# A change to a kernel

A Trainium2 kernel in raw Bass. Each change is traced through the code before it is run; then its result is given, and at the end why.

## The inputs

The reference program's inputs, by name, type and shape:

~~~text
x: float32 [1, 2048, 256]
ctx_2048: float32 [1, 1601, 512]
mask_S_fk1: float32 [2048]
mask_S_fk0: float32 [2048]
L0_xattn_Wq: float32 [256, 1024]
L0_xattn_Wk: float32 [512, 1024]
L0_xattn_Wv: float32 [512, 1024]
L0_xattn_Wo: float32 [1024, 256]
L0_xattn_bo: float32 [256]
L0_xattn_token_indices_A: int32 [2]
L0_xattn_token_indices_B: int32 [2]
L1_xattn_wq: float32 [256, 256]
L1_xattn_wk: float32 [512, 64]
L1_xattn_wv: float32 [512, 64]
L1_xattn_wo: float32 [256, 256]
L1_xattn_norm_w: float32 [256]
L2_xattn_Wq: float32 [256, 1024]
L2_xattn_Wk: float32 [512, 1024]
L2_xattn_Wv: float32 [512, 1024]
L2_xattn_Wo: float32 [1024, 256]
L2_xattn_bo: float32 [256]
L2_xattn_token_indices_A: int32 [2]
L2_xattn_token_indices_B: int32 [2]
L3_xattn_Wq: float32 [256, 1024]
L3_xattn_Wk: float32 [512, 1024]
L3_xattn_Wv: float32 [512, 1024]
L3_xattn_Wo: float32 [1024, 256]
L3_xattn_bo: float32 [256]
L3_xattn_token_indices_A: int32 [2]
L3_xattn_token_indices_B: int32 [2]
~~~

## The kernel

This version passes the check below. Parts that the changes do not touch are left out, as marked.

~~~python
from contextlib import ExitStack
import numpy as np
import concourse.bass as bass
from concourse import mybir
from concourse.alu_op_type import AluOpType as ALU
F32 = mybir.dt.float32
F32R = mybir.dt.float32r
I32 = mybir.dt.int32
ACT = mybir.ActivationFunctionType
AX = mybir.AxisListType
P128 = 128
BIG, HEADS, D = 3, 16, 64
GROUPS, D1 = 4, 16
ROUNDS = HEADS // GROUPS
NQ, NK, C, CC = 2048, 1601, 256, 512
PAIRS = HEADS // 2
QT, KT = NQ // P128, -(-NK // P128)
KREST = NK - (KT - 1) * P128
KP = NK + 1
KCH = [(0, 402), (402, 400), (802, 400), (1202, 400)]
JQ = NQ // 512
CT, CCT = C // P128, CC // P128
SUNITS = QT * len(KCH)
SUPPRESS, SCALE, EPS = 20.0, 0.125, 1e-5
NROWS = 5
NONE = 4096
SCALE1 = D1 ** -0.5
# ... lines 28 to 33 stand in the diff
SROWS = D + 4
MXROW = SROWS
# ... lines 36 to 38 left out
QUADS = BIG * PAIRS // 4
NW = BIG * PAIRS + 1
# ... lines 41 to 43 left out
def words(ap):
    return ap.bitcast(F32)
def part(n, j, parts=4):
    return range(n * j // parts, n * (j + 1) // parts)
PV = [range(t, min(t + 2, KT)) for t in range(0, KT, 2)]
STEPS = len(PV)
ROW_STEP = STEPS - 2
BEFORE_ROW = sum(len(PV[g + 1]) for g in range(ROW_STEP)) * JQ
def units(h, g):
    ahead = 0 if g + 1 < STEPS else 1
    return [(ahead, t, j) for t in PV[(g + 1) % STEPS] for j in range(JQ)] if h + ahead < HEADS else []
def s_tiles(h, g, u):
    if g >= ROW_STEP:
        v = u + (JQ * len(PV[ROW_STEP + 1]) if g > ROW_STEP else 0)
        return 2, (part(SUNITS, v, HU) if h + 2 < HEADS else range(0))
    v = JQ * sum(len(PV[i + 1]) for i in range(g)) + u
    if h + 1 >= HEADS:
        return 1, range(0)
    return 1, (part(SUNITS, v, BEFORE_ROW) if h == 0 else part(SUNITS, HU - BEFORE_ROW + v, HU))
# ... lines 63 to 78 left out
def pool_tiles(h):
    return list(range(3, KT if h + 1 < HEADS else 5))
def z_banks(H):
    return H + H // HEADS
def adds_before(tiles, H):
    return sum(2 * len(tiles(i % HEADS)) for i in range(H))
# ... lines 85 to 91 stand in the diff
        first = l * HEADS
        for q in range(QITEMS):
            out += [("s", first, i) for i in q_tiles(q)]
            if q == ROW_ITEM:
                out.append(("m", first, 0))
        for h in range(HEADS):
            for g in range(STEPS):
                for u in range(len(units(h, g))):
# ... lines 100 to 103 left out
                    ahead, tiles = s_tiles(h, g, u)
# ... lines 105 to 110 left out
RING = ring_order()
RING_AT = {k: i for i, k in enumerate(RING)}
DVE_AT = {}
for _k in RING:
    if _k[0] != "z":
        DVE_AT[_k] = len(DVE_AT) + 1
def before_order():
    out = [("c", t, 0) for t in range(KT)]
    out += [("k", 0, c) for c in range(4)]
    for qd in range(QUADS):
# ... lines 121 to 123 left out
        if qd == X_QUAD:
            out += [("x", i, 0) for i in range(QT // 2)]
# ... lines 126 to 132 stand in the diff
                if takes_row(h, g, u):
                    out.append(("m", h + 1, 0))
                if group_o_item(h, g, u) is not None:
# ... lines 136 to 142 stand in the diff
    return out + [("z", HEADS - 1, 0)] + [("o", ROUNDS - 1, i) for i in range(8)]
GRING = group_order()
# ... lines 145 to 151 stand in the diff
def attention_layers(nc, a):
    with ExitStack() as ctx:
        base = 16512
        def at(name, shape, offset, dt=F32):
            return nc.alloc_sbuf_tensor_at(name, shape, dt, offset=offset)
        def sem(name):
            return ctx.enter_context(nc.semaphore(name))
# ... lines 159 to 161 left out
        ident = at("ident", [128, 128], o)
        ones = at("ones", [128, 128], o + 512)
# ... lines 164 to 167 left out
        tok_i = at("tok_i", [NROWS, BIG, 4], o + 2624, I32)
        tok = at("tok", [NROWS, BIG, 4], o + 2688)
# ... lines 170 to 175 stand in the diff
        xacc = at("xacc", [128, CT, NQ], o)
        o += 16384
# ... lines 178 to 180 left out
        QS = [at(f"QS{b}", [128, NQ], o + 8192 * b, F32R) for b in range(3)]
        o += 3 * 8192
        QX = [at(f"QX{b}", [128, NQ], o + 8192 * b, F32R) for b in range(2)]
        o += 2 * 8192
        KS = [at(f"KS{b}", [128, KP], o + 6432 * b, F32R) for b in range(3)]
# ... lines 186 to 191 stand in the diff
        o += 2 * 6656
        P = at("P", [128, NP, JQ, 512], o)
        staging = [o + 32768 + 4096 * i for i in range(NSTG - 5)]
        xh = at("xh", [128, CT, NQ], o, F32R)
# ... lines 196 to 207 stand in the diff
        stw = [at(f"stw{i}", [128, 512], b) for i, b in enumerate(staging)]
        On = at("On", [128, NQ], o)
        Onl = at("Onl", [128, NQ], o, F32R)
        o += 8192
        Oraw = at("Oraw", [128, 2, 512], o)
        Zs = at("Zs", [128, 512], o + 4096)
        R4 = at("R4", [128, 512], o + 6144)
# ... lines 215 to 256 left out
        KG = [KS[1], KX[0], KS[0], KX[1]]
        GQ = [QX[0], QX[1], QS[2]]
        Q4hi, Q4lo = QS[0], QS[1]
        dK = dram("k_parts", (BIG * PAIRS, 2, 2, D, KP))
        dKG = dram("gk_parts", (2, 128, KP))
        dV = dram("v_tiles", (BIG * PAIRS, 128, KT, 128))
        dWq = dram("wq_parts", (BIG, 2, 128, PAIRS, CT, 128))
        dQ = dram("q_parts", (BIG * PAIRS, 2, 128, NQ))
        dExt = dram("key_rows", (BIG, NROWS, KP))
        dBias = dram("bias_rows", (2, 2, NQ))
        def bank(name):
            return ctx.enter_context(nc.psum_tensor(name, [128, 512], F32))
        ST = [bank(f"ST{i}") for i in range(3)]
        SS = [bank(f"SS{i}") for i in range(3)]
        OA, OB = bank("OA"), bank("OB")
# ... lines 272 to 278 stand in the diff
        d_wv = [sem(f"d_wv{b}") for b in range(2)]
# ... lines 280 to 283 left out
        pool_set, pool_sv, pool_vg = sem("pool_set"), sem("pool_sv"), sem("pool_vg")
# ... lines 285 to 303 left out
        dve_ss, act_z = sem("dve_ss"), sem("act_z")
        dve_m = sem("dve_m")
        pe_st, act_p, pe_pv = sem("pe_st"), sem("act_p"), sem("pe_pv")
        dve_a, pool_a = sem("dve_a"), sem("pool_a")
# ... lines 308 to 315 stand in the diff
        gpe_s, gdve_ss = sem("gpe_s"), sem("gdve_ss")
# ... lines 317 to 321 left out
        gpool_on = sem("gpool_on")
        def wait(eng, s, value):
            if value > 0:
                eng.wait_ge(s, value)
        def wait_bank(eng, at):
            if at < len(PB):
                return
            kind, n, c = BEFORE[at - len(PB)]
# ... lines 330 to 339 left out
        def wait_ring(eng, at):
            if at < len(SS):
                return
            kind, n, i = RING[at - len(SS)]
            if kind == "z":
                eng.wait_ge(act_z, z_banks(n) + i + 1)
            else:
                eng.wait_ge(dve_ss, DVE_AT[kind, n, i])
        def wait_group_ring(eng, at):
            if at < len(GS):
                return
# ... lines 351 to 361 stand in the diff
            wait(eng, dve_a, added_by(dve_tiles, H, t))
            wait(eng, pool_a, added_by(pool_tiles, H, t))
        def added_by(tiles, H, t):
            mine = tiles(H % HEADS)
            return adds_before(tiles, H) + 2 * (mine.index(t) + 1) if t in mine else 0
        def k_stored(m):
            return 32 + 64 * (m // 2) if m % 2 == 0 else 64 * (m // 2 + 1)
        def group_columns(w, first):
# ... lines 370 to 382 left out
        def _(sp):
# ... lines 384 to 569 left out
            def head(l, h):
# ... lines 571 to 573 left out
                if pair_going_out(l, h) is not None:
# ... lines 575 to 577 left out
                    max_row(H + 1)
# ... lines 579 to 584 stand in the diff
                    load_head_b(H + 3)
# ... lines 586 to 592 left out
                    load_head_qx(H + 2)
# ... lines 594 to 605 stand in the diff
                    src = (hi, lo)[r]
# ... lines 607 to 616 stand in the diff
                             words(mrow[:, :])).then_inc(gd_m, 16)
            def group_denominators(h):
                rows = Oraw[D1::QD, h % 2, :].rearrange("j (a b) -> j a b", b=D1)
                sp.wait_ge(gact_o, h + 1)
                wait(sp, gdve_r, h - 1)
                sp.dma_start(R[:, h % 2, 0:D1], rows).then_inc(gd_z, 16)
# ... lines 623 to 636 stand in the diff
                    if h > 0:
# ... lines 638 to 640 left out
                    if h + 1 < HEADS:
# ... lines 642 to 647 stand in the diff
                        sp.dma_start(gwo[:, :], a["gwo"][h // GROUPS, :, :]).then_inc(gd_wo, 16)
                    if h == HEADS - 3:
                        sp.wait_ge(gpe_q, JQ * HEADS // QHEADS)
                        for r in range(2):
                            load_wq(1, r)
                        for n in range(PAIRS, PAIRS + 2):
                            load_v(n)
                        load_wo(PAIRS)
                    sp.wait_ge(gpe_st, (h + 1) * HU)
                    if h == HEADS - 4:
                        load_head_k(HEADS)
                    if h == HEADS - 3:
# ... lines 660 to 667 stand in the diff
                load_head_kx(HEADS + 1)
# ... lines 669 to 682 left out
        def _(gp):
            gp.memset(ident[:, :], 0.0).then_inc(pool_set, 1)
            gp.wait_ge(pool_set, 1)
            gp.affine_select(out=ident[:, :], in_=ident[:, :], compare_op=ALU.not_equal, fill=1.0, base=0,
# ... lines 687 to 693 stand in the diff
            gp.wait_ge(act_g, 4)
            gp.memset(Vg[:, :, :].rearrange("p t (g d) -> p (t g) d", g=GROUPS)[:, :, D1:QD], 1.0).then_inc(pool_vg, 1)
            def divide(H, j):
                c, r, e = j // 2, slice(64 * (j % 2), 64 * (j % 2) + 64), H % 2
                if H % HEADS == HEADS - 1:
                    gp.wait_ge(dve_r, z_banks(H) + c + 1)
                else:
                    gp.wait_ge(d_r, r_spread(H))
                gp.wait_ge(act_o, 2 * H + c + 1)
                wait(gp, pe_o, 8 * (H // 2))
                wait(gp, pool_on, 4 * H + j)
                gp.tensor_tensor(On[64 * e:64 * e + 64, j * 512:(j + 1) * 512], Oraw[r, c, :], R[r, c, :], ALU.mult)\
                    .then_inc(pool_on, 1)
            def output_lo(n, j):
                q = slice(j * 512, (j + 1) * 512)
                gp.wait_ge(act_onh, 4 * split_before(n) + j + 1)
                gp.tensor_tensor(Onl[:, q], On[:, q], words(Onh[:, j % 2, :]), ALU.subtract).then_inc(pool_onl, 1)
            def head(H):
                first, l, h = adds_before(pool_tiles, H), H // HEADS, H % HEADS
                if pair_going_out(l, h) is not None:
                    for j in range(2, JQ):
                        output_lo(pair_going_out(l, h), j)
                for t in range(3, KT):
                    if t == KT - 1 and pair_ended(l, h) is not None:
# ... lines 718 to 723 stand in the diff
                        gp.wait_ge(pool_on, 4 * H - 3 + t - 7)
                    if t not in pool_tiles(H % HEADS):
                        continue
                    for c in range(2):
                        q = slice(2 * c, 2 * c + 2)
                        out = acc[H % 2][0:k, q, :]
                        gp.wait_ge(act_p, HU * H + JQ * t + 2 * c + 2)
                        if t == 3:
                            gp.wait_ge(dve_a, added_by(dve_tiles, H, 2) - 1 + c)
                        else:
                            gp.wait_ge(pool_a, first + 2 * (t - 4) + c + 1)
                        gp.tensor_tensor(out, out, P[0:k, slot(H, t), q, :], ALU.add).then_inc(pool_a, 1)
            def group_divide(h):
                g = h % GROUPS
                gp.wait_ge(gact_z, h + 1)
                if g == 0 and h > 0:
                    gp.wait_ge(gpe_o, 8 * (h // GROUPS))
                for j in range(JQ):
# ... lines 742 to 756 stand in the diff
                    i = n % QITEMS % NSTG
                    gp.wait_ge(act_qw, n + 1)
                    gp.tensor_tensor(stq[i][:, 0, :], stw[i][:, :], stq[i][:, 1, :], ALU.subtract)\
# ... lines 760 to 767 left out
        def _(pe):
            def transpose_x():
                pe.wait_ge(d_xin, 32)
                for i in range(QT // 2):
                    at = BEFORE_AT["x", i, 0]
                    wait_bank(pe, at)
                    for k in range(4):
                        t, ct = 2 * i + k // 2, k % 2
# ... lines 776 to 782 stand in the diff
                at, k = BEFORE_AT["c", t, 0], rows_of(t)
                wait_bank(pe, at)
                for ct in range(CCT):
                    last = pe.transpose(PB[at % 8][:, ct * 128:ct * 128 + k],
                                        c_land[0:k, t, ct * 128:(ct + 1) * 128], ident[0:k, 0:k])
                last.then_inc(pe_set, 1)
            pe.wait_ge(dve_cl, KT + 1)
            def project_k(m):
                pe.wait_ge(dve_wk, m + 1)
                for c, (o, w) in enumerate(KCH):
# ... lines 793 to 795 left out
                    for ct in range(CCT):
                        pe.matmul(bank, wkh[b][:, ct, :], ch[:, ct, k], start=ct == 0, stop=False)
                        pe.matmul(bank, wkh[b][:, ct, :], cl[:, ct, k], start=False, stop=False)
                        last = pe.matmul(bank, wkl[b][:, ct, :], ch[:, ct, k], start=False, stop=ct == CCT - 1)
# ... lines 800 to 933 left out
            def head(l, h):
                H = l * HEADS + h
                for g in range(STEPS):
                    for u, (on, t, j) in enumerate(units(h, g)):
# ... lines 938 to 942 left out
                        ahead, tiles = s_tiles(h, g, u)
                        for i in tiles:
                            s_tile(H + ahead, i)
                    pe.wait_ge(act_p, HU * H + JQ * (PV[g][-1] + 1))
                    for t in PV[g]:
# ... lines 948 to 952 left out
            def end(l):
                for i in range(8):
# ... lines 955 to 972 stand in the diff
                          KG[h % GROUPS][0:MROW, o:o + w], start=True, stop=True).then_inc(gpe_s, 1)
            def group_transpose_max(h):
                at = GRING_AT["m", h, 0]
                pe.wait_ge(gdve_m, h + 1)
                wait_group_ring(pe, at)
                pe.transpose(GS[at % 4][0:QT, 0:128], negm[:, :], ident[:, :]).then_inc(gpe_m, 1)
            def group_scores(h, t, j):
                n, k = HU * h + JQ * t + j, rows_of(t)
# ... lines 981 to 985 left out
            def group_values(h, t):
# ... lines 987 to 989 left out
                for j in range(JQ):
                    last = pe.matmul(OA[j * QD:j * QD + QD, :], Vg[0:k, t, g * QD:g * QD + QD],
# ... lines 992 to 998 left out
            def group_output(rnd, i):
# ... lines 1000 to 1002 left out
                if ct == 0:
                    pe.wait_ge(gpool_on, 4 * GROUPS * rnd + 4 * (GROUPS - 1) + j + 1)
# ... lines 1005 to 1007 left out
            def group_head(h):
                for g in range(STEPS):
                    for u, (on, t, j) in enumerate(units(h, g)):
# ... lines 1011 to 1013 left out
                        if group_o_item(h, g, u) is not None:
# ... lines 1015 to 1021 stand in the diff
                    for t in PV[g]:
                        group_values(h, t)
                    if takes_sums(h, g):
                        group_sums(h - 1)
# ... lines 1026 to 1044 stand in the diff
                pe.wait_ge(pool_vg, 1)
                pe.wait_ge(dve_sel, 4)
# ... lines 1047 to 1059 left out
            for t in range(QT):
                if t >= 3:
                    pe.wait_ge(dve_out, t - 2)
                for ct in range(CT):
                    last = pe.transpose(ST[t % 3][:, ct * 128:(ct + 1) * 128], xacc[:, ct, t * 128:(t + 1) * 128],
# ... lines 1065 to 1067 left out
        def _(act):
            def copy(out, in_):
                return act.activation(out, in_, ACT.Copy)
# ... lines 1071 to 1214 left out
            def head(l, h):
                H = l * HEADS + h
                for g in range(STEPS):
# ... lines 1218 to 1225 left out
                    if g == 4 and pair_ended(l, h) is not None:
                        weights_hi(pair_ended(l, h))
                    if g == STEPS - 2 and pair_ended(l, h) is not None:
                        for j in range(2):
                            output_hi(pair_ended(l, h), j)
                if h == 0:
                    wait_stored(l, range(5))
# ... lines 1233 to 1243 stand in the diff
                copy(Z2[:, h % 2, :], GS[GRING_AT["z", h, 0] % 4][:, :]).then_inc(gact_z, 1)
            def group_take_o(h):
                act.wait_ge(gpe_pv, KT * (h + 1))
                wait(act, gpe_z, h - 1)
                wait(act, gpool_on, 4 * (h - 1))
                copy(Oraw[:, h % 2, :], OA[:, :]).then_inc(gact_o, 1)
            def group_exps(h, t, j):
                n, k, at = HU * h + JQ * t + j, rows_of(t), KT * h + t
# ... lines 1252 to 1254 left out
                act.activation(PG[slot(h, t) * JQ + j][0:k, :], ST[n % 3][0:k, :], ACT.Exp, scale=SCALE1).then_inc(gact_p, 1)
            def group_head(h):
                for g in range(STEPS):
                    if takes_sums(h, g - 1):
# ... lines 1259 to 1281 stand in the diff
                for h in range(HEADS):
                    group_head(h)
# ... lines 1284 to 1291 left out
        def _(dve):
# ... lines 1293 to 1299 left out
            def split_group():
                dve.wait_ge(act_wk, 1)
                for r in range(2):
                    last = dve.tensor_tensor(group_columns(wkl[0], r * D1), group_columns(wk_raw[r], 0),
# ... lines 1304 to 1313 left out
            def split_wq(n):
                dve.wait_ge(act_wq, n + 1)
                dve.tensor_tensor(wqs_l[n % 2][:, :, :], wq_raw[n % 2][:, :, :], wqs_h[n % 2][:, :, :], ALU.subtract)\
                    .then_inc(dve_wq, 1)
            def take_k(m, chunks=range(4)):
                for c in chunks:
# ... lines 1320 to 1322 left out
                    dve.tensor_tensor(skl[m % 2][:, o:o + w], bank[:, 0:w], skh[m % 2][:, o:o + w], ALU.subtract)\
# ... lines 1324 to 1330 stand in the diff
                    dve.tensor_copy(tok[:, :, :], tok_i[:, :, :]).then_inc(dve_tok, 1)
                    dve.wait_ge(dve_tok, 1)
                    dve.tensor_scalar(tok_add[:, :, :], tok[:, :, :], 0.0, float(NK), ALU.is_lt, ALU.mult).then_inc(dve_tok, 1)
                    dve.wait_ge(dve_tok, 2)
                    dve.tensor_tensor(tok[:, :, :], tok[:, :, :], tok_add[:, :, :], ALU.add).then_inc(dve_tok, 1)
# ... lines 1336 to 1445 left out
            def head(l, h):
                H = l * HEADS + h
                for g in range(STEPS):
                    for u in range(len(units(h, g))):
# ... lines 1450 to 1453 left out
                        ahead, tiles = s_tiles(h, g, u)
# ... lines 1455 to 1458 left out
                    if h + 1 < HEADS:
                        for t in dve_tiles(h)[g:g + 1]:
                            add(H, t)
                    else:
                        for t in PV[g]:
                            if t in dve_tiles(h):
                                add(H, t)
                    if h > 0 and g == 2:
# ... lines 1467 to 1484 stand in the diff
                dve.tensor_reduce(mpart[h % 2][:, i // len(KCH), c:c + 1], GS[GRING_AT["s", h, i] % 4][:, 0:w],
                                  AX.X, ALU.max).then_inc(gdve_ss, 1)
            def group_head_max(h):
                dve.wait_ge(gdve_ss, GDVE_AT["s", h, SUNITS - 1])
                wait(dve, gpe_m, h)
                dve.tensor_reduce(negm[:, :], mpart[h % 2][:, :, :], AX.X, ALU.max, negate=True).then_inc(gdve_m, 1)
            def group_max_row(h):
                dve.wait_ge(gpe_m, h + 1)
                wait(dve, gd_m, 16 * h)
                dve.tensor_copy(mrow[:, :], GS[GRING_AT["m", h, 0] % 4][0:QT, 0:128]).then_inc(gdve_ss, 1)
            def group_reciprocals(h):
                dve.wait_ge(gd_z, 16 * (h + 1))
                wait(dve, gd_r, 16 * (h - 1))
                dve.reciprocal(R[:, h % 2, D1:2 * D1], R[:, h % 2, 0:D1]).then_inc(gdve_r, 1)
            def group_add(rnd, i):
                ct, j = i % CT, i // CT
                dve.wait_ge(gpe_o, 8 * rnd + i + 1)
                x = xacc[:, ct, j * 512:(j + 1) * 512]
                dve.tensor_tensor(x, GS[GRING_AT["o", rnd, i] % 4][:, :], x, ALU.add).then_inc(gdve_ss, 1)
            def group_head(h):
                for g in range(STEPS):
                    for u in range(len(units(h, g))):
                        if takes_row(h, g, u):
                            group_max_row(h + 1)
# ... lines 1509 to 1549 stand in the diff
                for i in range(8):
# ... lines 1551 to 1589 left out
    gwq = np.stack([quadrants(gq[:, :, r]) for r in range(ROUNDS)] + [quadrants(gq[:, :, 0])])
    gwo = np.zeros((ROUNDS, GROUPS, QD, C), f)
# ... lines 1592 to 1618 left out
~~~

## The check

Each version is built for the chip and then run in the instruction-level simulator with its race detector on. The run must end, and the outputs must be finite and agree with the reference within bounds. A version can fail by a data race, a semaphore race, a deadlock, NaN or inf, wrong values, a read of memory that it has not written, or a refusal by the build. The simulator fills memory that was never written with NaN and refuses most reads of bytes that still belong to an earlier tile.

## Change 1, to the kernel above

~~~diff
--- before.py
+++ after.py
@@ -28,6 +28,9 @@
 QD = 32
 QHEADS = 8
 MROW = 3 * QD + D1
+EARLY = 8
+Q_ORDER = (1, 2, 3, 0)
+Q_UNITS = SUNITS // JQ
 NP = 7
 HU = KT * JQ
 QITEMS = PAIRS * JQ
@@ -85,7 +88,14 @@
 def group_o_item(h, g, u):
     return 4 * g + u // 2 if h % GROUPS == 1 and h > GROUPS and g < 2 and u % 2 == 0 else None
 def group_q_item(h, g, u):
-    return 2 * g + u // 4 if h % QHEADS == QHEADS - 2 and h + 2 < HEADS and g < 2 and u % 4 == 1 else None
+    return 2 * g + u // 4 if h == GROUPS and g < 2 and u % 4 == 1 else None
+def group_split_item(h, g, u):
+    return 2 * g + u // 4 if h == QHEADS - 2 and g < 2 and u % 4 == 1 else None
+def group_tiles(h, g, u):
+    if h > 0 or g >= ROW_STEP:
+        return s_tiles(h, g, u)
+    v = JQ * sum(len(PV[i + 1]) for i in range(g)) + u
+    return 1, [EARLY + i for i in part(SUNITS - EARLY, v, BEFORE_ROW)]
 def ring_order():
     out = []
     for l in range(BIG):
@@ -126,7 +136,8 @@
         out += [("k", 1 + 4 * qd + i, c) for i in range(4) for c in range(4)]
     return out
 def group_order():
-    out = [("q", 0, j) for j in range(JQ)] + [("s", 0, i) for i in range(SUNITS)] + [("m", 0, 0)]
+    out = [("i", 0, j) for j in range(3)] + [("w", 0, 0), ("i", 0, 3)]
+    out += [("s", 0, i) for i in range(SUNITS)] + [("m", 0, 0)] + [("s", 1, i) for i in range(EARLY)]
     for h in range(HEADS):
         for g in range(STEPS):
             for u in range(len(units(h, g))):
@@ -136,7 +147,7 @@
                     out.append(("o", h // GROUPS - 1, group_o_item(h, g, u)))
                 if group_q_item(h, g, u) is not None:
                     out.append(("q", h // QHEADS + 1, group_q_item(h, g, u)))
-                ahead, tiles = s_tiles(h, g, u)
+                ahead, tiles = group_tiles(h, g, u)
                 out += [("s", h + ahead, i) for i in tiles]
             if takes_sums(h, g):
                 out.append(("z", h - 1, 0))
@@ -145,7 +156,7 @@
 GRING_AT = {k: i for i, k in enumerate(GRING)}
 GDVE_AT = {}
 for _k in GRING:
-    if _k[0] != "z":
+    if _k[0] not in "ziw":
         GDVE_AT[_k] = len(GDVE_AT) + 1
 BEFORE = before_order()
 BEFORE_AT = {k: i for i, k in enumerate(BEFORE)}
@@ -170,6 +181,7 @@
         tok_add = at("tok_add", [NROWS, BIG, 4], o + 2752)
         row_no = at("row_no", [NROWS, 8], o + 2816, I32)
         first_row = at("first_row", [NROWS, 1], o + 2848)
+        eps = at("eps", [128, 1], o + 2944)
         nw = at("nw", [128, CT], o + 2880)
         bo = at("bo", [128, BIG, CT], o + 2912)
         o += 3072
@@ -186,6 +198,8 @@
         o += 3 * 6432
         gwq = at("gwq", [128, CT, 128], o - 6432)
         gwo = at("gwo", [128, C], o - 6432 + 1024)
+        gw0 = at("gw0", [128, CT, 128], o - 6432 + 2048)
+        pick = at("pick", [128, JQ, 128], o - 6432 + 3072)
         KX = [at(f"KX{b}", [128, KP], o + 6432 * b, F32R) for b in range(2)]
         o += 2 * 6432
         Vp = [at(f"Vp{b}", [128, KT, 128], o + 6656 * b) for b in range(2)]
@@ -196,12 +210,13 @@
         xl = at("xl", [128, CT, NQ], o + 16384, F32R)
         PG = [at(f"PG{i}", [128, 512], o + 2048 * i) for i in range(NP * JQ)]
         x_out = at("x_out", [128, QT, C], o)
-        rawQ = at("rawQ", [128, NQ], o + 32768)
+        Q0 = at("Q0", [128, 512], o + 16384)
         o += 8192 * NP
         acc = [at(f"acc{b}", [128, JQ, 512], o + 8192 * b) for b in range(2)]
         wqh = at("wqh", [128, PAIRS, CT, 128], o, F32R)
         wql = at("wql", [128, PAIRS, CT, 128], o + 8192, F32R)
-        xq = at("xq", [128, CT, NQ], o)
+        inv = at("inv", [128, NQ], o)
+        Q1 = at("Q1", [128, NQ], o + 8192)
         o += 16384
         staging = [o + 4096 * i for i in range(5)] + staging
         stq = [at(f"stq{i}", [128, 2, 512], b, F32R) for i, b in enumerate(staging)]
@@ -272,7 +287,7 @@
         OAB = [OA, OB]
         PB = ST + SS + [OA, OB]
         GS = SS + [OB]
-        GB = [ST[0], ST[1], OA, OB]
+        QB = ST + [OA]
         d_xin, d_msk, d_tok, d_key = sem("d_xin"), sem("d_msk"), sem("d_tok"), sem("d_key")
         d_small = sem("d_small")
         d_wk = [sem(f"d_wk{b}") for b in range(2)]
@@ -308,8 +323,11 @@
         act_o, dve_r, d_r, pool_on = sem("act_o"), sem("dve_r"), sem("d_r"), sem("pool_on")
         pe_out, dve_out, d_out = sem("pe_out"), sem("dve_out"), sem("d_out")
         gd_k, gd_wq, gd_wo = sem("gd_k"), sem("gd_wq"), sem("gd_wo")
-        act_sq, pe_sq, dve_var = sem("act_sq"), sem("pe_sq"), sem("dve_var")
-        dve_inv, act_rms, g_xq = sem("dve_inv"), sem("act_rms"), sem("g_xq")
+        act_sq, pe_sq, act_rms, dve_inv = sem("act_sq"), sem("pe_sq"), sem("act_rms"), sem("dve_inv")
+        pe_inv, act_inv = sem("pe_inv"), sem("act_inv")
+        gd_k0, gd_w0, dve_gw, dve_pick = sem("gd_k0"), sem("gd_w0"), sem("dve_gw"), sem("dve_pick")
+        gpe_w, gdve_q0, gact_q0, gd_first = sem("gpe_w"), sem("gdve_q0"), sem("gact_q0"), [sem(f"gd_first{i}") for i in range(2)]
+        gdve_q, gpool_q = sem("gdve_q"), sem("gpool_q")
         pool_ones, dve_sel = sem("pool_ones"), sem("dve_sel")
         gpe_q, gact_q, gpe_o = sem("gpe_q"), sem("gact_q"), sem("gpe_o")
         gd_q, gd_m = [sem(f"gd_q{b}") for b in range(3)], sem("gd_m")
@@ -351,11 +369,19 @@
             kind, n, i = GRING[at - len(GS)]
             if kind == "z":
                 eng.wait_ge(gact_z, n + 1)
+            elif kind == "i":
+                eng.wait_ge(act_inv, i + 1)
+            elif kind == "w":
+                eng.wait_ge(gdve_q0, 1)
             else:
                 eng.wait_ge(gdve_ss, GDVE_AT[kind, n, i])
         def wait_group_q(eng, rnd):
-            for h in range(QHEADS * rnd, QHEADS * rnd + QHEADS):
-                eng.wait_ge(gd_q[h % 3], 64 * (h // 3 + 1))
+            for b in range(2):
+                eng.wait_ge(gd_first[b], 64)
+            for h in range(QHEADS * rnd + 1, QHEADS * rnd + QHEADS):
+                eng.wait_ge(gd_q[h % 3], q_stacked(h))
+        def q_stacked(h):
+            return 64 * len(range(h % 3 or 3, h + 1, 3))
         def wait_added(eng, H, t):
             if t == 0:
                 t = 1
@@ -579,6 +605,12 @@
                 elif H + 1 < end:
                     sp.wait_ge(pe_z, z_banks(H))
                     load_wq(l + 1, 0)
+                if l == 0 and h + 1 == HEADS:
+                    sp.wait_ge(pool_ones, 3)
+                    stack_k(0, gd_k0)
+                    load_gwq(0)
+                    load_gw0()
+                    sp.dma_start(gwo[:, :], a["gwo"][0, :, :]).then_inc(gd_wo, 16)
                 sp.wait_ge(pe_st, HU * (H + 1))
                 if H + 3 < end:
                     load_head_k(H + 3)
@@ -594,12 +626,24 @@
                 if h % 2 == 1 and H + 4 < end:
                     sp.wait_ge(pe_pv, KT * (H + 1))
                     load_v(H // 2 + 2)
+            def load_gw0():
+                for i in range(GROUPS):
+                    sp.dma_start(gw0[:, :, i * QD:i * QD + D1], a["gwq"][0, :, :, 0:D1]).then_inc(gd_w0, 16)
             def load_gwq(rnd):
                 for r in range(2):
                     for ct in range(CT):
                         sp.dma_start(gwq[:, ct, 64 * r:64 * r + 64].rearrange("p (g d) -> p g d", d=D1),
                                      a["gwq"][2 * rnd + r, :, ct, :].rearrange("p (g d) -> p g d", d=QD)[:, :, 0:D1])\
                             .then_inc(gd_wq, 16)
+            def stack_first(j, parts):
+                sp.wait_ge(gpool_q, Q_ORDER.index(j + parts - 1) + 1)
+                q = slice(j * 512, (j + parts) * 512)
+                for i in range(4):
+                    sp.dma_start(words(GQ[0][i * QD:i * QD + D1, q]), words((Q4hi, Q4lo)[i // 2][0:D1, q]))\
+                        .then_inc(gd_first[j - 1], 16)
+            def stack_k(g, done):
+                k = slice(g * QD, g * QD + QD)
+                stack(KG[g], dKG[0, k, :], dKG[1, k, :], (0, 1, 0, 1), QD, done)
             def stack(to, hi, lo, order, height, done):
                 for i, r in enumerate(order):
                     rows = height if i < 3 else D1
@@ -607,10 +651,10 @@
                     sp.dma_start(words(to[i * QD:i * QD + rows, :]), src[0:rows, :]).then_inc(done, 16)
             def group_q(h):
                 g = h % QHEADS
-                if g == 0:
-                    sp.wait_ge(gdve_ss, GDVE_AT["q", h // QHEADS, JQ - 1])
+                if h == 1 or g == 0:
+                    sp.wait_ge(gpool_q, JQ * (h // QHEADS + 1))
                 q = slice(g * D1, g * D1 + D1)
-                stack(GQ[h % 3], words(Q4hi[q, :]), words(Q4lo[q, :]), (0, 1, 0, 1), D1, gd_q[h % 3])
+                stack(GQ[h % 3], words(Q4hi[q, :]), words(Q4lo[q, :]), (0, 0, 1, 1), D1, gd_q[h % 3])
             def group_max(h):
                 sp.wait_ge(gdve_ss, GDVE_AT["m", h, 0])
                 sp.dma_start(words(GQ[h % 3][MROW:MROW + 1, :]).rearrange("o (t p) -> o t p", p=128),
@@ -623,14 +667,13 @@
                 sp.wait_ge(gdve_r, h + 1)
                 sp.dma_start(rows, R[:, h % 2, D1:2 * D1]).then_inc(gd_r, 16)
             def group_layer():
-                sp.wait_ge(pe_st, HU * HEADS)
-                load_gwq(0)
-                sp.dma_start(gwo[:, :], a["gwo"][0, :, :]).then_inc(gd_wo, 16)
-                sp.wait_ge(pool_ones, GROUPS + 3)
-                for g in range(GROUPS):
-                    k = slice(g * QD, g * QD + QD)
-                    stack(KG[g], dKG[0, k, :], dKG[1, k, :], (0, 0, 1, 1), QD, gd_k)
-                for h in range(3):
+                sp.wait_ge(pool_ones, GROUPS + 2)
+                for g in range(1, GROUPS):
+                    stack_k(g, gd_k)
+                sp.wait_ge(pool_ones, GROUPS + 4)
+                stack_first(1, 1)
+                stack_first(2, 2)
+                for h in range(1, 3):
                     group_q(h)
                 group_max(0)
                 for h in range(HEADS):
@@ -642,6 +685,7 @@
                         group_max(h + 1)
                     if h == 0:
                         sp.wait_ge(gpe_q, JQ)
+                        sp.wait_ge(dve_gw, 1)
                         load_gwq(1)
                     if h % GROUPS == 1 and h > GROUPS:
                         sp.wait_ge(gpe_o, 8 * (h // GROUPS))
@@ -660,8 +704,8 @@
                         load_head_kx(HEADS)
                     if h == HEADS - 2:
                         load_head_k(HEADS + 2)
-                for b in range(3):
-                    sp.wait_ge(gd_q[b], 64 * len(range(b, HEADS, 3)))
+                for h in range(HEADS - 3, HEADS):
+                    sp.wait_ge(gd_q[h % 3], q_stacked(h))
                 for H in range(HEADS, HEADS + 3):
                     load_head_b(H)
                 group_denominators(HEADS - 1)
@@ -687,7 +731,8 @@
                              pattern=[[-1, 128]], channel_multiplier=1).then_inc(pool_set, 1)
             gp.memset(ones[:, :], 1.0).then_inc(pool_set, 1)
             gp.iota(row_no[:, 0:1], [[0, 1]], base=0, channel_multiplier=1).then_inc(pool_set, 1)
-            gp.wait_ge(pool_set, 4)
+            gp.memset(eps[:, :], EPS).then_inc(pool_set, 1)
+            gp.wait_ge(pool_set, 5)
             gp.wait_ge(d_bias, 32)
             gp.memset(sv[64:128, :, KT - 1, :], 0.0).then_inc(pool_sv, 1)
             gp.wait_ge(pool_sv, 1)
@@ -718,6 +763,14 @@
                         for j in range(2):
                             output_lo(pair_ended(l, h), j)
                     k = rows_of(t)
+                    if H == HEADS - 1 and t == 5:
+                        gp.wait_ge(pe_st, HU * (HEADS - 1))
+                        gp.wait_ge(pool_a, first + 2 * len(pool_tiles(HEADS - 1)))
+                        gp.memset(gw0[:, :, :], 0.0).then_inc(pool_ones, 1)
+                        gp.memset(words(GQ[0][:, :]), 0.0).then_inc(pool_ones, 1)
+                        gp.wait_ge(pool_ones, 2)
+                        gp.memset(words(KG[0][3 * QD:4 * QD, :]), 1.0).then_inc(pool_ones, 1)
+                        gp.wait_ge(pool_ones, 3)
                     if H % HEADS > 0 and t in (7, 8, 9, 10):
                         gp.wait_ge(pool_a, first + 2 * min(t - 3, len(pool_tiles(H % HEADS))))
                         divide(H - 1, t - 7)
@@ -742,15 +795,27 @@
                     q = slice(j * QD, j * QD + QD)
                     gp.tensor_tensor(On[g * QD:g * QD + QD, j * 512:(j + 1) * 512], Oraw[q, h % 2, :], Z2[q, h % 2, :],
                                      ALU.mult).then_inc(gpool_on, 1)
+            def q_lo(whole, n, j):
+                q = slice(j * 512, (j + 1) * 512)
+                gp.wait_ge(gact_q, n + 1)
+                gp.tensor_tensor(Q4lo[:, q], whole[:, q], words(Q4hi[:, q]), ALU.subtract).then_inc(gpool_q, 1)
             def group_layer():
                 gp.wait_ge(pe_st, HU * HEADS)
                 gp.wait_ge(pool_on, 4 * HEADS)
-                for k in KG:
+                for k in KG[1:]:
                     gp.memset(words(k[3 * QD:4 * QD, :]), 1.0).then_inc(pool_ones, 1)
-                gp.wait_ge(pool_ones, GROUPS)
-                for q in GQ:
+                gp.wait_ge(pool_ones, GROUPS + 2)
+                for q in GQ[1:]:
                     gp.memset(words(q[:, :]), 0.0).then_inc(pool_ones, 1)
+                for n in range(JQ):
+                    q_lo(On, n, Q_ORDER[n])
+                gp.wait_ge(gpool_q, JQ)
                 for h in range(HEADS):
+                    if h == QHEADS - 2:
+                        gp.wait_ge(gpool_on, JQ * h)
+                        for j in range(JQ):
+                            q_lo(Q1, JQ + j, j)
+                        gp.wait_ge(gpool_q, 2 * JQ)
                     group_divide(h)
             for l in range(BIG):
                 for n in range(QITEMS * l, QITEMS * (l + 1)):
@@ -776,7 +841,7 @@
                         last = pe.transpose(PB[at % 8][:, k * 128:(k + 1) * 128],
                                             x_land[t // 8][:, t % 8, ct * 128:(ct + 1) * 128], ident[:, :])
                     last.then_inc(pe_x, 1)
-            pe.wait_ge(pool_set, 4)
+            pe.wait_ge(pool_set, 5)
             for t in range(KT):
                 if t % 4 == 0:
                     pe.wait_ge(d_c[t // 4], 16)
@@ -955,18 +1020,29 @@
                     last_output(l * PAIRS + PAIRS - 1, i)
             def group_project(rnd, j):
                 at = GRING_AT["q", rnd, j]
-                pe.wait_ge(gd_wq, 64 * (rnd + 1))
-                if rnd == 0:
-                    pe.wait_ge(g_xq, j + 1)
+                pe.wait_ge(dve_gw, rnd + 1)
                 wait_group_ring(pe, at)
                 for ct in range(CT):
-                    last = pe.matmul(GS[at % 4][:, :], gwq[:, ct, :], xq[:, ct, j * 512:(j + 1) * 512],
+                    last = pe.matmul(GS[at % 4][:, :], gwq[:, ct, :], xacc[:, ct, j * 512:(j + 1) * 512],
+                                     start=ct == 0, stop=ct == CT - 1)
+                last.then_inc(gpe_q, 1)
+            def first_project(j):
+                pe.wait_ge(dve_gw, 1)
+                pe.wait_ge(dve_ss, DVE_AT["o", PAIRS - 1, CT * j + CT - 1])
+                for ct in range(CT):
+                    last = pe.matmul(QB[j][:, :], gwq[:, ct, :], xacc[:, ct, j * 512:(j + 1) * 512],
                                      start=ct == 0, stop=ct == CT - 1)
                 last.then_inc(gpe_q, 1)
             def group_s(h, i):
                 at = GRING_AT["s", h, i]
-                if i == 0:
-                    pe.wait_ge(gd_q[h % 3], 64 * (h // 3 + 1))
+                if h > 0 and i == 0:
+                    pe.wait_ge(gd_k, 16 * 4 * (GROUPS - 1))
+                    pe.wait_ge(gd_q[h % 3], q_stacked(h))
+                if h == 0 and i == 0:
+                    pe.wait_ge(gd_k0, 16 * 4)
+                    pe.wait_ge(gdve_q0, 2)
+                if h == 0 and i in (Q_UNITS, 2 * Q_UNITS):
+                    pe.wait_ge(gd_first[i // Q_UNITS - 1], 64)
                 wait_group_ring(pe, at)
                 qt, (o, w) = i // len(KCH), KCH[i % len(KCH)]
                 pe.matmul(GS[at % 4][:, 0:w], GQ[h % 3][0:MROW, qt * 128:(qt + 1) * 128],
@@ -1015,7 +1091,7 @@
                             group_output(h // GROUPS - 1, group_o_item(h, g, u))
                         if group_q_item(h, g, u) is not None:
                             group_project(h // QHEADS + 1, group_q_item(h, g, u))
-                        ahead, tiles = s_tiles(h, g, u)
+                        ahead, tiles = group_tiles(h, g, u)
                         for i in tiles:
                             group_s(h + ahead, i)
                     pe.wait_ge(gact_p, HU * h + JQ * (PV[g][-1] + 1))
@@ -1026,19 +1102,33 @@
             def group_layer():
                 pe.wait_ge(act_p, HU * HEADS)
                 pe.wait_ge(act_o, 2 * HEADS)
+                first_project(0)
+                pe.wait_ge(act_sq, CT * JQ)
+                for ct in range(CT):
+                    for j in range(JQ):
+                        last = pe.matmul(OA[j * QD:j * QD + QD, :], ones[:, 0:QD], PG[CT * j + ct][:, :],
+                                         start=ct == 0, stop=ct == CT - 1)
+                last.then_inc(pe_sq, 1)
+                pe.wait_ge(dve_gw, 1)
+                for ct in range(CT):
+                    last = pe.matmul(OB[:, :], gw0[:, ct, :], xacc[:, ct, 0:512], start=ct == 0, stop=ct == CT - 1)
+                last.then_inc(gpe_w, 1)
+                first_project(1)
+                first_project(2)
+                pe.wait_ge(act_rms, 1)
+                first_project(3)
+                pe.wait_ge(dve_pick, JQ)
+                pe.wait_ge(dve_inv, 1)
                 for j in range(JQ):
-                    pe.wait_ge(act_sq, j + 1)
-                    for ct in range(CT):
-                        last = pe.matmul(GB[j][:, :], ones[:, :], PG[2 * j + ct][:, :], start=ct == 0, stop=ct == CT - 1)
-                    last.then_inc(pe_sq, 1)
-                pe.wait_ge(dve_ss, DVE_AT["o", PAIRS - 1, 7])
-                pe.wait_ge(dve_var, JQ)
-                for j in range(JQ):
-                    group_project(0, j)
-                pe.wait_ge(gd_k, 16 * 4 * GROUPS)
+                    at = GRING_AT["i", 0, j]
+                    wait_group_ring(pe, at)
+                    pe.matmul(GS[at % 4][:, :], pick[:, j, :], R4[:, :], start=True, stop=True).then_inc(pe_inv, 1)
                 for i in range(SUNITS):
                     group_s(0, i)
                 group_transpose_max(0)
+                for i in range(EARLY):
+                    group_s(1, i)
+                pe.wait_ge(gdve_q, JQ)
                 for t in PV[0]:
                     for j in range(JQ):
                         group_scores(0, t, j)
@@ -1233,11 +1323,21 @@
                 if h + 1 == HEADS:
                     take_last_z(H)
                 take_o(H)
-            def group_hi(rnd, j):
-                act.wait_ge(gpe_q, 4 * rnd + j + 1)
-                if rnd > 0 and j == 0:
-                    wait_group_q(act, rnd - 1)
-                copy(Q4hi[:, j * 512:(j + 1) * 512], GS[GRING_AT["q", rnd, j] % 4][:, :]).then_inc(gact_q, 1)
+            def group_hi(whole, n, j):
+                if n < JQ:
+                    act.wait_ge(gdve_q, n + 1)
+                else:
+                    act.wait_ge(gdve_ss, GDVE_AT["q", 1, j])
+                if n == JQ:
+                    wait_group_q(act, 0)
+                copy(Q4hi[:, j * 512:(j + 1) * 512], whole[:, j * 512:(j + 1) * 512]).then_inc(gact_q, 1)
+            def take_inv(j):
+                act.wait_ge(pe_inv, j + 1)
+                copy(inv[:, j * 512:(j + 1) * 512], GS[GRING_AT["i", 0, j] % 4][:, :]).then_inc(act_inv, 1)
+            def first_hi():
+                act.wait_ge(gdve_q0, 1)
+                act.wait_ge(pool_ones, 3)
+                copy(GQ[0][:, 0:512], Q0[:, :]).then_inc(gact_q0, 1)
             def group_take_z(h):
                 act.wait_ge(gpe_z, h + 1)
                 wait(act, gpool_on, 4 * (h - 1))
@@ -1259,23 +1359,27 @@
                         group_take_z(h - 1)
                     for u, (on, t, j) in enumerate(units(h, g)):
                         group_exps(h + on, t, j)
-                        if group_q_item(h, g, u) is not None:
-                            group_hi(h // QHEADS + 1, group_q_item(h, g, u))
+                        if group_split_item(h, g, u) is not None:
+                            group_hi(Q1, JQ + group_split_item(h, g, u), group_split_item(h, g, u))
                 group_take_o(h)
             def group_layer():
                 act.wait_ge(pe_pv, KT * HEADS)
                 act.wait_ge(pe_z, z_banks(HEADS))
-                for j in range(JQ):
-                    act.wait_ge(dve_ss, DVE_AT["o", PAIRS - 1, 2 * j + 1])
-                    for ct in range(CT):
-                        last = act.activation(PG[2 * j + ct][:, :], xacc[:, ct, j * 512:(j + 1) * 512], ACT.Square)
-                    last.then_inc(act_sq, 1)
-                for j in range(JQ):
-                    q = slice(j * 512, (j + 1) * 512)
-                    act.wait_ge(dve_inv, j + 1)
-                    act.activation(On[:, q], On[:, q], ACT.Sqrt).then_inc(act_rms, 1)
-                for j in range(JQ):
-                    group_hi(0, j)
+                for i in range(CT * JQ):
+                    act.wait_ge(dve_ss, DVE_AT["o", PAIRS - 1, i])
+                    act.activation(PG[i][:, :], xacc[:, i % CT, i // CT * 512:i // CT * 512 + 512], ACT.Square)\
+                        .then_inc(act_sq, 1)
+                act.wait_ge(pe_sq, 1)
+                act.wait_ge(dve_r, z_banks(HEADS))
+                act.activation(Zs[:, :], OA[:, :], ACT.Sqrt, scale=1.0 / C, bias=eps[:, 0:1]).then_inc(act_rms, 1)
+                take_inv(0)
+                take_inv(1)
+                first_hi()
+                take_inv(2)
+                group_hi(On, 0, Q_ORDER[0])
+                take_inv(3)
+                for n in range(1, JQ):
+                    group_hi(On, n, Q_ORDER[n])
                 for t in PV[0]:
                     for j in range(JQ):
                         group_exps(0, t, j)
@@ -1324,7 +1428,7 @@
                         .then_inc(dve_k, 1)
             def key_rows(l):
                 if l == 0:
-                    dve.wait_ge(pool_set, 4)
+                    dve.wait_ge(pool_set, 5)
                     dve.wait_ge(d_tok, 16 * BIG)
                     dve.wait_ge(d_key, 16)
                     dve.tensor_scalar(first_row[:, :], row_no[:, 0:1], 0.0, None, ALU.is_equal)
@@ -1467,18 +1571,40 @@
                         reciprocals(H - 1)
                     if g == 4 and pair_ended(l, h) is not None:
                         weights_lo(pair_ended(l, h))
+            def scale_gwq():
+                for ct in range(CT):
+                    last = dve.tensor_scalar(gwq[:, ct, :], gwq[:, ct, :], nw[:, ct:ct + 1], None, ALU.mult)
+                return last
+            def group_weights():
+                dve.wait_ge(d_small, 16 * (BIG + 1))
+                dve.wait_ge(pe_st, HU * (HEADS - 1))
+                for j in range(JQ):
+                    dve.tensor_scalar(pick[:, j, :], ones[:, :], ident[:, j * QD:j * QD + 1], None, ALU.mult)\
+                        .then_inc(dve_pick, 1)
+                dve.wait_ge(gd_w0, 64)
+                for ct in range(CT):
+                    dve.tensor_scalar(gw0[:, ct, :], gw0[:, ct, :], nw[:, ct:ct + 1], None, ALU.mult)
+                dve.wait_ge(gd_wq, 64)
+                scale_gwq().then_inc(dve_gw, 1)
             def end(l):
                 H, n = l * HEADS + HEADS - 1, l * PAIRS + PAIRS - 1
+                if l == 0:
+                    group_weights()
                 for c in range(2):
                     last_reciprocals(H, c)
                 for i in range(8):
                     add_output(n, i)
                     if l == 1 and i % 2 == 1 and i > 1:
                         split_x(l + 1, (i - 3) // 2)
-            def group_lo(rnd, j):
+            def scaled(j):
                 q = slice(j * 512, (j + 1) * 512)
-                dve.wait_ge(gact_q, 4 * rnd + j + 1)
-                dve.tensor_tensor(Q4lo[:, q], GS[GRING_AT["q", rnd, j] % 4][:, :], Q4hi[:, q], ALU.subtract).then_inc(gdve_ss, 1)
+                dve.wait_ge(gpe_q, j + 1)
+                dve.wait_ge(act_inv, j + 1)
+                dve.tensor_tensor(On[:, q], QB[j][:, :], inv[:, q], ALU.mult).then_inc(gdve_q, 1)
+            def scaled_next(j):
+                q = slice(j * 512, (j + 1) * 512)
+                dve.wait_ge(gpe_q, JQ + j + 1)
+                dve.tensor_tensor(Q1[:, q], GS[GRING_AT["q", 1, j] % 4][:, :], inv[:, q], ALU.mult).then_inc(gdve_ss, 1)
             def group_s_max(h, i):
                 w, c = KCH[i % len(KCH)][1], i % len(KCH)
                 dve.wait_ge(gpe_s, h * SUNITS + i + 1)
@@ -1509,41 +1635,39 @@
                         if group_o_item(h, g, u) is not None:
                             group_add(h // GROUPS - 1, group_o_item(h, g, u))
                         if group_q_item(h, g, u) is not None:
-                            group_lo(h // QHEADS + 1, group_q_item(h, g, u))
-                        ahead, tiles = s_tiles(h, g, u)
+                            scaled_next(group_q_item(h, g, u))
+                        ahead, tiles = group_tiles(h, g, u)
                         for i in tiles:
                             group_s_max(h + ahead, i)
                     if g == ROW_STEP - 1 and h + 1 < HEADS:
                         group_head_max(h + 1)
                     if g == 0 and h > 0:
                         group_reciprocals(h - 1)
+                    if g == 0 and h == GROUPS - 1:
+                        dve.wait_ge(gd_wq, 128)
+                        scale_gwq().then_inc(dve_gw, 1)
             def group_layer():
+                dve.wait_ge(act_rms, 1)
+                dve.reciprocal(R4[:, :], Zs[:, :]).then_inc(dve_inv, 1)
+                dve.wait_ge(pool_on, 4 * HEADS)
                 for j in range(GROUPS):
                     dve.tensor_scalar(sel[:, j * QD:(j + 1) * QD], ones[:, 0:QD], ident[:, j * QD + D1:j * QD + D1 + 1],
                                       None, ALU.mult).then_inc(dve_sel, 1)
-                dve.wait_ge(d_small, 64)
-                def scaled(j):
-                    q = slice(j * 512, (j + 1) * 512)
-                    dve.wait_ge(act_rms, j + 1)
-                    for ct in range(CT):
-                        last = dve.scalar_tensor_tensor(xq[:, ct, q], xacc[:, ct, q], nw[:, ct:ct + 1], On[:, q],
-                                                        ALU.mult, ALU.mult)
-                    last.then_inc(g_xq, 1)
-                for j in range(JQ):
-                    q = slice(j * 512, (j + 1) * 512)
-                    dve.wait_ge(pe_sq, j + 1)
-                    dve.tensor_scalar(rawQ[:, q], GB[j][:, :], 1.0 / C, EPS, ALU.mult, ALU.add).then_inc(dve_var, 1)
-                    dve.wait_ge(dve_var, j + 1)
-                    dve.reciprocal(On[:, q], rawQ[:, q]).then_inc(dve_inv, 1)
-                    if j > 0:
-                        scaled(j - 1)
-                scaled(JQ - 1)
-                for j in range(JQ):
-                    group_lo(0, j)
+                dve.wait_ge(gpe_w, 1)
+                dve.wait_ge(act_inv, 1)
+                dve.tensor_tensor(Q0[:, :], OB[:, :], inv[:, 0:512], ALU.mult).then_inc(gdve_q0, 1)
+                scaled(1)
+                dve.wait_ge(gact_q0, 1)
+                dve.tensor_tensor(GQ[0][64:128, 0:512], Q0[64:128, :], GQ[0][64:128, 0:512], ALU.subtract)\
+                    .then_inc(gdve_q0, 1)
                 for i in range(SUNITS):
+                    if i in (4, 8, 12):
+                        scaled(Q_ORDER[i // 4])
                     group_s_max(0, i)
                 group_head_max(0)
                 group_max_row(0)
+                for i in range(EARLY):
+                    group_s_max(1, i)
                 for h in range(HEADS):
                     group_head(h)
                 group_reciprocals(HEADS - 1)
~~~

### Trace

1. Hunks in order.
- Constants `EARLY`=8, `Q_ORDER`=(1,2,3,0), `Q_UNITS`=64/4=16.
- `group_q_item` moves from h=6 to h=4; `group_split_item`, at h=6, and `group_tiles` are new.
- `group_order` begins i0, i1, i2, w, i3, then 64 s items, m, and eight s items of head 1. `GDVE_AT` skips z, i and w.
- New buffers are `eps`, `gw0`, `pick`, `Q0`, `inv` and `Q1`; `rawQ` and `xq` go.
- `QB`=ST+[OA] replaces `GB`. Semaphores and ring waits for "i" and "w" are new, with `q_stacked` and `gd_first`.
- SP loads head-0 keys, `gwq`, `gw0` and `gwo` during head 15, and stacks Q in order (0,0,1,1).
- Pool does early memsets at H=15, t=5, and `q_lo`.
- PE gains `first_project`, the square sums into OA, the OB product and the `pick` broadcast. ACT gains squares, one Sqrt, `take_inv` and `first_hi`. DVE gains `group_weights`, `scaled` and `scaled_next`.

2. Space. KS[2] holds `gwq` 0–1024, `gwo` to 2048, `gw0` to 3072 and `pick` to 5120, under 6432. `bo` ends at 2912+24=2936, so `eps` at 2944 fits below 3072. `inv` and `Q1` fill acc's 16384 bytes exactly. `Q0` is PG[8]'s 2048 bytes. There is no net growth.

3. Are KS[2], KS[1] and QX[0] free during head 15? Heads 14, 13 and 14 used them last, and Pool first does `gp.wait_ge(pe_st, HU * (HEADS - 1))`, after head 14's scores. DVE waits the same value before `pick`, and SP waits `pool_ones` 3 before its loads. Head 16's keys load inside the group layer (`load_head_k(HEADS)` at h=12). No overlap found.

4. Can the Pool wait at t=5 hang? `pool_tiles(15)` is [3,4], so the wait is first+4, and both adds were issued at t=3 and t=4. SP's wait on `pool_ones` 3 needs only these and `pe_st`. DVE's `group_weights` in `end(0)` needs 64 on `gd_w0` and 64 on `gd_wq`, four DMAs each. No cycle.

5. Norm arithmetic. ACT squares item i=CT*j+ct into PG[i], after the matching "o" add. PE sums it into OA rows 32j..32j+31; each j has its own quadrant, so four `start`s do not clear one another, as the Trainium skill says of zero regions in its PSUM page. Sqrt(OA/C+eps), reciprocal to R4, then `pick[:, j, :]` is one only on partition 32j, so `inv` block j is that row on all 128 partitions. `gwq` times `nw`, then times `inv`, equals the old normalised input projected. `eps` is covered through `pool_set` 5, which PE and DVE wait for long before ACT's chain.

6. Banks at the start. ST[0..2] are free after `act_p` HU*HEADS, and OA and OB after `act_o` 2*HEADS. `first_project(3)` overwrites OA only after `act_rms`, the reader of the square sums. `first_project(3)` waits dve_ss for item 7, so SS is drained of "o" items; the last z copies precede Sqrt on ACT.

7. Ring by hand. i0,i1,i2 go to GS[0..2], w to GS[3]=OB, i3 at index 4 to GS[0] after act_inv 1. s0 (index 5) waits act_inv 2, s1 act_inv 3, s2 gdve_q0 1, s3 (index 8) act_inv 4, s4 waits s0's maximum. PE's w matmul is issued in program at OB, as listed.

8. Does this start cross-wait? ACT: take 0, take 1, `first_hi` (gdve_q0 1), take 2, `group_hi` (gdve_q 1), take 3. DVE: Q0 (gpe_w, act_inv 1), scaled(1) (gpe_q 2, act_inv 2), subtract (gact_q0). i3 needs only act_inv 1, so PE reaches s0 with gdve_q0 2. At DVE i=4, 8, 12 come scaled(2), (3), (0); act_inv 3 and 4 depend on gdve_q 1, already given. Every wait has an earlier producer.

9. Head 0 Q. `gw0` repeats head 0's 16 columns at 0, 32, 64 and 96 over zeros, so `first_hi` gives hi everywhere and the DVE subtract puts lo in rows 64–127. Both SBUF inputs start at partition 64. Keys go (0,1,0,1) against Q (0,0,1,1): all four products, as before. Columns 512–1023 come from gd_first[0] at i=16, the rest from gd_first[1] at i=32; they need gpool_q 1 and 3, reached through gdve_q 1 and 3 (DVE i=8). Row 112 is later written by `group_max(0)`.

10. `q_stacked`: h=1 gives 64, h=3 gives 64 (head 0 no longer counts), h=4 gives 128, h=6 gives 128. These agree with four DMAs per stack.

11. Reuse of ST, OA and On: scores and values start after `gdve_q` 4, which covers every QB read. `scaled` writes On after `gpe_q`, issued behind the last outputs on PE, and after `pool_on` 4*HEADS. Pool divides into On only after `gpool_q` 4, itself after ACT's reads.

12. Early tiles. `group_tiles` at h=0 divides 56 over 40 trips (v=0..39), giving 8..63; PE, DVE and `group_order` all use it, with 0..7 issued after m on each. SP stacks heads 1 and 2 before `group_max(0)`, so `group_s(1, 0)` is fed.

13. Second projection. It now reads `xacc` itself: is it changed first? `group_add` begins at h=5 and waits `gpe_o`, which PE issues after the h=4 projections. `gwq` is reloaded after `gpe_q` 4 and `dve_gw` 1, rescaled at h=3 after `gd_wq` 128, and PE waits `dve_gw` 2.

14. Could SP's `group_q(8)`, now waiting `gpool_q` 8, hang? Pool first wants gpool_on 24, hence divide(5), which needs `group_denominators(5)` on SP. The old wait was for the fourth lo of h=6, which DVE issues after `group_reciprocals(5)` and its gd_z 96; so in the passing order denominators(5) already precedes group_q(8). What remains is PE's sums(5) occurring before `group_s(8, 0)` at g=5 of head 6; `takes_sums` is not printed. Reciprocals(5) at g=0 make an earlier step likely, but that line cannot be checked here.

15. Are `inv` and `Q1` overwritten by `load_wq(1, r)` at h=13, guarded by `gpe_q` 8? SP passed `gpool_q` 8 before that, which follows both Q1 reads and, through gdve_ss, the `inv` read. `wait_group_q` holds ACT until heads 1–7 are stacked; Q4lo follows ACT.

16. No fault is visible. The riskiest places are the SP/Pool chain of step 14 and the early memset of QX[0]; `gp.wait_ge(pe_st, HU * (HEADS - 1))` closes the latter. The forecast is a pass, with a hang through the unseen `takes_sums` as the main remaining risk.

Verdict before the run: it passes the check (chance of passing: 79 in 100).

### Result

The version passed the check. It also gave the right result on a Trainium2 chip.

## Why change 1 passed

A near version failed with a semaphore race:

~~~text
SemaphoreRace: SP (I-1162) increments semaphore 212:gd_first from 64 to 80 and is not ordered after PE (I-15754)'s wait for it >= 64, which can be met by SP (I-1157) (incremented it to 16), SP (I-1158) (incremented it to 32), SP (I-1159) (incremented it to 48), SP (I-1160) (incremented it to 64) and also by SP (I-1158) (incremented it to 32), SP (I-1159) (incremented it to 48), SP (I-1160) (incremented it to 64) and this update: on hardware the wait may pass after either.
~~~

From that version to this one:

~~~diff
--- before.py
+++ after.py
@@ -327,5 +327,5 @@
         pe_inv, act_inv = sem("pe_inv"), sem("act_inv")
         gd_k0, gd_w0, dve_gw, dve_pick = sem("gd_k0"), sem("gd_w0"), sem("dve_gw"), sem("dve_pick")
-        gpe_w, gdve_q0, gact_q0, gd_first = sem("gpe_w"), sem("gdve_q0"), sem("gact_q0"), sem("gd_first")
+        gpe_w, gdve_q0, gact_q0, gd_first = sem("gpe_w"), sem("gdve_q0"), sem("gact_q0"), [sem(f"gd_first{i}") for i in range(2)]
         gdve_q, gpool_q = sem("gdve_q"), sem("gpool_q")
         pool_ones, dve_sel = sem("pool_ones"), sem("dve_sel")
@@ -377,5 +377,6 @@
                 eng.wait_ge(gdve_ss, GDVE_AT[kind, n, i])
         def wait_group_q(eng, rnd):
-            eng.wait_ge(gd_first, 128)
+            for b in range(2):
+                eng.wait_ge(gd_first[b], 64)
             for h in range(QHEADS * rnd + 1, QHEADS * rnd + QHEADS):
                 eng.wait_ge(gd_q[h % 3], q_stacked(h))
@@ -640,5 +641,5 @@
                 for i in range(4):
                     sp.dma_start(words(GQ[0][i * QD:i * QD + D1, q]), words((Q4hi, Q4lo)[i // 2][0:D1, q]))\
-                        .then_inc(gd_first, 16)
+                        .then_inc(gd_first[j - 1], 16)
             def stack_k(g, done):
                 k = slice(g * QD, g * QD + QD)
@@ -1042,5 +1043,5 @@
                     pe.wait_ge(gdve_q0, 2)
                 if h == 0 and i in (Q_UNITS, 2 * Q_UNITS):
-                    pe.wait_ge(gd_first, 64 * (i // Q_UNITS))
+                    pe.wait_ge(gd_first[i // Q_UNITS - 1], 64)
                 wait_group_ring(pe, at)
                 qt, (o, w) = i // len(KCH), KCH[i % len(KCH)]
~~~

The place where the near version broke is the pair of stacks for head 0's Q. `stack_first(1, 1)` and `stack_first(2, 2)` each issue four DMAs of 16 from SP. Between them stands only the second stack's wait for `gpool_q` 3, which tells nothing about the first four DMAs' landing.

The near version counted both stacks on one `gd_first`, and PE waited `64 * (i // Q_UNITS)`, so 64 at i=16. The message shows the fault: SP's I-1162 may increment without being ordered after PE's I-15754, and the wait for 64 can be met by I-1157 to I-1160, or by I-1158 to I-1160 plus that update. Columns 512 to 1023 could then be read before they are complete.

The deciding rule is in the message, and the Trainium skill's DMA page says the same: completion is not FIFO per issuing engine, and in-flight DMAs sharing a semaphore can fill one another's count.

Here `.then_inc(gd_first[j - 1], 16)` gives each stack its own semaphore. PE waits `gd_first[i // Q_UNITS - 1]` for 64: index 0 at i=16 (qt 4, column 512), index 1 at i=32 (qt 8, column 1024). Each 64 is the whole of its four DMAs, so no other increment can stand in. `wait_group_q` waits for 64 on both.

The trace in hindsight. The forecast was right. Step 9 came nearest: it placed `gd_first[0]` at i=16 and `gd_first[1]` at i=32, but never asked why two semaphores are needed, and step 16 named the SP/Pool chain and the early memset as riskiest instead.

One claim in step 8 is false: "act_inv 3 and 4 depend on gdve_q 1". `take_inv(2)`, which gives 3, stands before `group_hi(On, 0, Q_ORDER[0])`; only 4 depends on it. The conclusion holds.

Step 14's open doubt about a hang is settled by the pass. Step 3's last users of `KS[2]`, `KS[1]` and `QX[0]` rested on left-out lines, as did `takes_sums` in step 14.

To carry over. When one load is split into parts that a consumer waits for separately, check whether the parts can be in flight together; if so, a partial count on a shared DMA semaphore does not say which part landed, and each part needs its own.
